# A change to a kernel

A Trainium2 kernel in raw Bass. Each change is traced through the code before it is run; then its result is given, and at the end why.

## The inputs

The reference program's inputs, by name, type and shape:

~~~text
x: float32 [12500, 128]
src: int32 [412500]
dst: int32 [412500]
edge_attr_32: float32 [412500, 32]
edge_weight: float32 [412500]
L0_gnn_w_in: float32 [128, 64]
L0_gnn_b_in: float32 [64]
L0_gnn_w_f1: float32 [32, 64]
L0_gnn_b_f1: float32 [64]
L0_gnn_w_f2: float32 [64, 64]
L0_gnn_b_f2: float32 [64]
L0_gnn_w_o1: float32 [64, 128]
L0_gnn_b_o1: float32 [128]
L0_gnn_w_o2: float32 [128, 128]
L0_gnn_b_o2: float32 [128]
L1_gnn_W: float32 [128, 128]
L1_gnn_b: float32 [128]
L1_gnn_gamma: float32 [128]
L1_gnn_beta: float32 [128]
~~~

## The kernel

This version passes the check below. Parts that the changes do not touch are left out, as marked.

~~~python
from contextlib import ExitStack
import concourse.bass as bass
from concourse import mybir
F32 = mybir.dt.float32
BF16 = mybir.dt.bfloat16
I32 = mybir.dt.int32
U32 = mybir.dt.uint32
ALU = mybir.AluOpType
ACT = mybir.ActivationFunctionType
AX = mybir.AxisListType
P = 128
N, E = 12500, 412500
D, F, R = 128, 64, 32
J = 8
GE = J * P
G = -(-E // GE)
SEEN = G * GE - E
GC = -(-G // P)
# ... lines 19 to 31 left out
def ready(g, depth):
    return g + 1 + depth
# ... lines 34 to 52 left out
class Memory:
    def __init__(self, nc, ctx):
# ... lines 55 to 79 left out
        self.flag_i = sb("flag_i", [1, 1], I32)
# ... lines 81 to 94 left out
        self.work = sb("work", [P, WORK])
# ... lines 96 to 106 left out
def setup(nc, m, io):
    ps, work = m.ps, m.work
# ... lines 109 to 122 left out
    flag_f = work[0:1, 5900:5901]
# ... lines 124 to 128 left out
    with ExitStack() as ctx:
# ... lines 130 to 137 left out
        s_sp, s_fl, s_trash = sem("span_row"), sem("flag_steps"), sem("trash_set")
# ... lines 139 to 147 left out
        def _(sp):
            for name in ("src", "dst"):
                a, t = given[name], ig[name]
                sp.wait_ge(s_pad, 1 if name == "src" else 2)
                full = G // P
                sp.dma_start(t.rearrange("p (c e) -> p c e", c=GC)[:, 0:full, :],
                             a[0:full * P * GE].rearrange("(c p e) -> p c e", p=P, e=GE)).then_inc(s_idx[name], 16)
                rest = G - 1 - full * P
                sp.dma_start(t[0:rest, full * GE:(full + 1) * GE],
                             a[full * P * GE:(G - 1) * GE].rearrange("(p e) -> p e", e=GE)).then_inc(s_idx[name], 16)
                sp.dma_start(t[rest:rest + 1, full * GE + SEEN:(full + 1) * GE],
                             a[(G - 1) * GE:E].rearrange("(p e) -> p e", p=1)).then_inc(s_idx[name], 16)
# ... lines 160 to 246 left out
                                             m.ident[0:ng, 0:ng])
                        t.then_inc(s_cols, 1)
                        n += 1
            pe.wait_ge(s_lim, 4)
            for c in range(GC):
                t = pe.matmul(psM[:, c * P:(c + 1) * P], lim[:, c:c + 1].to_broadcast([P, P]), m.ident[:, :],
                              start=True, stop=True)
            t.then_inc(s_limT, 1)
            pe.transpose(psS[0:1, 0:P], lim[:, 3 * GC:3 * GC + 1], m.ident[:, :]).then_inc(s_limT, 1)
            pe.wait_ge(s_w, 16 * (NW + 1))
            pe.sem_inc(s_h, 2)
            def turn(q, s, turn_):
                pe.wait_ge(s_xb[s], 16 * turn_ + 16)
                pe.wait_ge(s_xTc, free(q))
                for t in range(B):
                    tr = pe.transpose(psT[s][:, NP * t:NP * t + NP], xb[s][:, D * t:D * t + D],
                                      m.ident[0:NP, 0:NP])
                tr.then_inc(s_xT, 1)
                pe.wait_ge(s_xTc, ready(q, 2))
                pe.wait_ge(s_hb, free(q))
                for t in range(B):
                    mm = pe.matmul(psH[s][:, F * t:F * t + F], xT[s][:, NP * t:NP * t + NP], m.w_in_s[:, :],
                                   start=True, stop=True)
                mm.then_inc(s_h, 1)
            over(pe, NB, turn)
        @block.vector
        def _(dve):
            nc.vector.memset(m.w1_s[:, :, :], 0.0)
            nc.vector.memset(m.w2_s[:, :], 0.0)
            nc.vector.memset(m.zeros[:, :], 0.0).then_inc(s_const, 1)
            nc.vector.memset(ig["src"][:, (GC - 1) * GE:GC * GE], PAD_NODE).then_inc(s_pad, 1)
            nc.vector.memset(ig["dst"][:, (GC - 1) * GE:GC * GE], PAD_NODE).then_inc(s_pad, 1)
            nc.vector.memset(m.half[:, :], 0.5)
            nc.vector.memset(m.ones[:, :], 1.0).then_inc(s_const, 1)
            nc.vector.memset(m.split[:, :], 1.0).then_inc(s_const, 1)
            dve.wait_ge(s_const, 3)
            nc.vector.memset(m.split[0:1, :], float(P)).then_inc(s_const, 1)
            for a, name in enumerate(("src", "dst")):
                dve.wait_ge(s_idx[name], 48)
                nc.vector.tensor_copy(fg[name], ig[name]).then_inc(s_fg, 1)
            dve.wait_ge(s_fg, 2)
            v = fg["dst"].rearrange("p (c e) -> p c e", c=GC)
            nc.vector.tensor_reduce(lim[:, 0:GC], v, AX.X, ALU.min).then_inc(s_lim, 1)
            nc.vector.tensor_reduce(lim[:, GC:2 * GC], v, AX.X, ALU.max).then_inc(s_lim, 1)
            dve.wait_ge(s_lim, 2)
            nc.vector.tensor_tensor(lim[:, 2 * GC:3 * GC], lim[:, GC:2 * GC], lim[:, 0:GC],
                                    ALU.subtract).then_inc(s_lim, 1)
            dve.wait_ge(s_lim, 3)
            nc.vector.tensor_reduce(lim[:, 3 * GC:3 * GC + 1], lim[:, 2 * GC:3 * GC], AX.X, ALU.max).then_inc(s_lim, 1)
            n = 0
            for name in ("src", "dst"):
                o = cols[name].rearrange("p (g j) -> p j g", j=J)
                for c in range(GC):
                    ng = P if (c + 1) * P <= GPAD else GPAD - c * P
                    for jh in range(2):
                        dve.wait_ge(s_cols, n + 1)
                        nc.vector.tensor_copy(o[:, 4 * jh:4 * jh + 4, c * P:c * P + ng],
                                              psC[n % 2].rearrange("p (j g) -> p j g", j=4)[:, :, 0:ng]).then_inc(s_colsdone, 1)
                        n += 1
            dve.wait_ge(s_pool, 6)
            dve.wait_ge(s_colsdone, n)
            nc.vector.tensor_scalar(m.srcT[:, :], m.srcF[:, :], m.trash[:, 0:1], None, ALU.subtract).then_inc(s_srcT, 1)
            for n in range(2 * GC):
                name, c = ("src", "dst")[n // GC], n % GC
                piece = ig[name][:, c * GE:(c + 1) * GE]
                if n >= 1:
                    dve.wait_ge(s_hl, n)
                nc.vector.tensor_scalar(hi_i, piece, 7, None, ALU.logical_shift_right).then_inc(s_int, 1)
                nc.vector.tensor_scalar(lo_i, piece, P - 1, None, ALU.bitwise_and).then_inc(s_int, 1)
                dve.wait_ge(s_int, 2 * n + 2)
                if n >= 2:
                    dve.wait_ge(s_hlst[n % 2], 16 * (n // 2))
                nc.vector.tensor_copy(hl[n % 2][:, 0, :], hi_i)
                nc.vector.tensor_copy(hl[n % 2][:, 1, :], lo_i).then_inc(s_hl, 1)
            dve.wait_ge(s_limT, 2)
            nc.vector.tensor_copy(m.base_bc[:, :], psM).then_inc(s_bc, 1)
            nc.vector.tensor_copy(m.base_i[:, :], psM[0:1, :]).then_inc(s_bc, 1)
            nc.vector.tensor_scalar(work[:, 5950:5951], m.trash[:, 0:1], float(TRASH), None, ALU.subtract).then_inc(s_bc, 1)
            dve.wait_ge(s_bc, 3)
            nc.vector.tensor_scalar(m.winid[:, :], m.base_bc[:, :], work[:, 5950:5951], None, ALU.add).then_inc(s_bc, 1)
            nc.vector.tensor_reduce(flag_f, psS[0:1, 0:P], AX.X, ALU.max).then_inc(s_fl, 1)
            dve.wait_ge(s_fl, 1)
            nc.vector.tensor_scalar(m.flag_i[:, :], flag_f, float(P), None, ALU.is_lt).then_inc(s_fl, 1)
            dve.sem_inc(s_hb, 2)
            dve.sem_inc(s_hst[0], 32)
            dve.sem_inc(s_hst[1], 32)
            def bias(q, s, turn):
                dve.wait_ge(s_h, ready(q, 2))
                dve.wait_ge(s_hst[s], 16 * turn + 32)
                nc.vector.tensor_tensor(hb[s].rearrange("p (t f) -> p t f", t=B),
                                        psH[s].rearrange("p (t f) -> p t f", t=B),
                                        m.bin_s[0:NP, :].unsqueeze(1).to_broadcast([NP, B, F]), ALU.add).then_inc(s_hb, 1)
            over(dve, NB, bias)
def filter_layer(nc, m, io):
    ps, work = m.ps, m.work
    def slots(at, width, n=2):
        return [work[:, at + width * s:at + width * s + width] for s in range(n)]
    attr = slots(0, J * R)
    weight = slots(512, J)
    srow = [v[0:2, :].bitcast(BF16) for v in slots(544, GE // 2)]
    drow = [v[0:2, :].bitcast(BF16) for v in slots(1568, GE // 2)]
    hwin = slots(2592, F)
    attrT = work[:, 2720:2976]
    log1p = work[:, 2976:3488]
    relu = work[:, 3488:4000]
    hid = slots(4000, 512)
    pick = slots(5024, J * P)
    same = slots(7072, J * P)
    weighed = work[:, 9120:9632]
    msg = slots(9632, J * F)
    summed = slots(10656, J * F)
    sidx = [v.bitcast(U32) for v in slots(11680, J)]
    earlier = slots(11696, J)
    first = work[:, 11712:11712 + J]
    count = slots(11720, 2)
    gidx = [v.bitcast(U32) for v in slots(11730, J)]
    grow = slots(5024, J * F)
    one_lo = work[:, 6048:6560].bitcast(BF16)
    one_hi = work[:, 6560:6560 + 396].bitcast(BF16)
    dst_i = work[:, 2592:2592 + J].bitcast(I32)
    lo_i = work[:, 2600:2600 + J].bitcast(I32)
    hi_i = work[:, 2608:2608 + J].bitcast(I32)
    lo_f = work[:, 2616:2616 + J]
    hi_f = work[:, 2624:2624 + J]
    NHI = NT // P
    deg_hl = work[0:NHI, 9120:9120 + P]
    degrow = m.arena[0:1, :]
    ps_attr = ps[:, 1, 0:2 * P]
    ps_deg = ps[0:1, 0, 0:P]
    ps_hid = ps[:, 1, :]
    ps_filt = ps[:, 2, :]
    ps_row = ps[:, 3, :]
    ps_sum = ps[:, 4, :]
    ps_src = ps[:, 5:7, :].rearrange("p a b -> p (a b)")
    ps_dst = ps[:, 7, :]
    with ExitStack() as ctx:
        def sem(name):
            return ctx.enter_context(nc.semaphore(name))
        loaded = [sem("group_loaded0"), sem("group_loaded1")]
        gathered = [sem("rows_gathered0"), sem("rows_gathered1")]
        attr_turned, attr_copied, hid_made, ln_made, hid_done = (
            sem("attr_turned"), sem("attr_copied"), sem("hid_made"), sem("ln_made"), sem("hid_done"))
        act_steps = sem("act_steps")
        src_out, dst_out, same_done, pick_done = (
            sem("src_broadcast"), sem("dst_broadcast"), sem("same_done"), sem("pick_done"))
        filt_made, row_picked, weighed_done, msg_done = (
            sem("filter_made"), sem("rows_picked"), sem("weighed_done"), sem("msg_done"))
        sum_made, sum_copied, first_done, idx_done = (
            sem("sum_made"), sem("sum_copied"), sem("first_done"), sem("idx_done"))
        deg_turned, deg_added, gidx_done, pool_turn = (
            sem("deg_turned"), sem("deg_added"), sem("gidx_done"), sem("pool_turn"))
        digits, onehots, deg_counted, deg_stored = (
            sem("dst_digits"), sem("onehots_done"), sem("deg_counted"), sem("deg_stored"))
        deg_final = sem("deg_final")
        block = ctx.enter_context(nc.Block())
        def load(sp, g, s, turn, windows, last=False):
            at = E - GE if last else g * GE
            sp.dma_start(attr[s], io["edge_attr"][bass.ds(at, GE), :].rearrange("(p j) r -> p (j r)", p=P)).then_inc(loaded[s], 16)
            sp.dma_start(weight[s], io["edge_weight"][bass.ds(at, GE)].rearrange("(p j) -> p j", p=P)).then_inc(loaded[s], 16)
            sp.dma_start(srow[s], m.src_hl[bass.ds(g, 1), :, :].rearrange("o t e -> (o t) e")).then_inc(loaded[s], 16)
            if windows:
                sp.dma_start(drow[s], m.dst_hl[bass.ds(g, 1), :, :].rearrange("o t e -> (o t) e")).then_inc(loaded[s], 16)
                base = sp.value_load(m.base_i[0:1, bass.ds(g, 1)], min_val=0, max_val=N)
                sp.dma_start(hwin[s], m.h_tab[bass.ds(base, P), :]).then_inc(loaded[s], 16)
        def loads(windows):
            return 16 * (5 if windows else 3)
        def sync_way(sp, windows):
            load(sp, 0, 0, 0, windows)
            load(sp, 1, 1, 0, windows)
            with sp.Fori(0, (G - 3) // 2) as i:
                for s in range(2):
                    sp.wait_ge(msg_done, 2 * i + s + 2)
                    load(sp, 2 * i + s + 2, s, i + 1, windows)
            sp.wait_ge(msg_done, G - 3 + 2)
            load(sp, G - 1, 0, 0, windows, last=True)
        @block.sync
        def _(sp):
            flag = sp.value_load(m.flag_i[0:1, 0:1], min_val=0, max_val=1)
            with sp.If(flag == 1):
                sync_way(sp, True)
                sp.wait_ge(deg_final, 1)
                sp.dma_start(m.deg_tab.rearrange("(o n) -> o n", o=1), degrow).then_inc(deg_stored, 16)
            with sp.Else():
                sync_way(sp, False)
                sp.wait_ge(deg_final, 1)
                sp.dma_start(m.deg_tab.rearrange("(h l) -> h l", l=P), deg_hl).then_inc(deg_stored, 16)
            sp.wait_ge(deg_stored, 16)
        def pe_front_a(pe, g, s, turn, windows):
            pe.wait_ge(loaded[s], loads(windows) * (turn + 1))
            pe.wait_ge(ln_made, free(g))
            for q in range(2):
                t = pe.transpose(ps_attr[:, P * q:P * q + P], attr[s][:, P * q:P * q + P], m.ident[:, :])
            t.then_inc(attr_turned, 1)
            if windows:
                pick_half(pe, g, s, 0)
            pe.wait_ge(same_done, free(g))
            for q in range(2):
                mm = pe.matmul(ps_src[:, 512 * q:512 * q + 512], m.split[:, :], srow[s][:, 512 * q:512 * q + 512],
                               start=True, stop=True)
            mm.then_inc(src_out, 1)
        def pick_half(pe, g, s, q):
            pe.wait_ge(pick_done, 2 * g + q + 1)
            pe.matmul(ps_dst, m.split[:, :], drow[s][:, 512 * q:512 * q + 512], start=True, stop=True).then_inc(dst_out, 1)
        def pe_front_b(pe, g, s, turn, windows):
            pe.wait_ge(attr_copied, ready(g, 1))
            for q in range(4):
                mm = pe.matmul(ps_hid[:, P * q:P * q + P], m.w1_s[:, q % 2, :], attrT[:, P * (q // 2):P * (q // 2) + P],
                               start=True, stop=True)
            mm.then_inc(hid_made, 1)
            if windows:
                pick_half(pe, g, s, 1)
        def pe_back_a(pe, g, s, turn, windows):
            pe.wait_ge(hid_done, ready(g, 1))
            pe.wait_ge(weighed_done, free(g))
            pe.matmul(ps_filt, m.ones[:, :], m.b2_s[:, :], start=True, stop=False, skip_group_check=True)
            for q in range(J // 2):
                mm = pe.matmul(ps_filt[:, P * q:P * q + P], hid[s][:, P * q:P * q + P], m.w2_s[:, :],
                               start=False, stop=(q == J // 2 - 1), skip_group_check=True)
            mm.then_inc(filt_made, 1)
            if windows:
                pe.wait_ge(pick_done, 2 * g + 3)
                pe.wait_ge(deg_added, free(g))
                for q in range(2):
                    mm = pe.matmul(ps_deg, count[s][:, q:q + 1], m.ident[:, :], start=(q == 0), stop=(q == 1))
                mm.then_inc(deg_turned, 1)
                pe.wait_ge(msg_done, free(g))
                for j in range(J):
                    mm = pe.matmul(ps_row[:, F * j:F * j + F], pick[s][:, P * j:P * j + P], hwin[s][:, :],
                                   start=True, stop=True)
                mm.then_inc(row_picked, 1)
            else:
                pe.wait_ge(onehots, ready(g, 0))
                for j in range(J):
                    mm = pe.matmul(ps_dst[0:NHI, 0:P], one_hi.rearrange("p (j h) -> p j h", j=J)[:, j, :],
                                   one_lo[:, P * j:P * j + P], start=False, stop=False, skip_group_check=True)
                mm.then_inc(deg_counted, 1)
        def pe_back_b(pe, g, s, turn, windows):
            pe.wait_ge(same_done, ready(g, 1))
            pe.wait_ge(msg_done, ready(g, 1))
            pe.wait_ge(sum_copied, free(g))
            for j in range(J):
                mm = pe.matmul(ps_sum[:, F * j:F * j + F], same[s][:, P * j:P * j + P], msg[s][:, F * j:F * j + F],
                               start=True, stop=True)
            mm.then_inc(sum_made, 1)
        def tensor_way(pe, windows):
            def first_(g, s, turn):
                pe_front_a(pe, g, s, turn, windows)
                pe_front_b(pe, g, s, turn, windows)
            def step(g, s, turn):
                n, ns, nturn = g + 1, 1 - s, turn + s
                pe_front_a(pe, n, ns, nturn, windows)
                pe_back_a(pe, g, s, turn, windows)
                pe_front_b(pe, n, ns, nturn, windows)
                pe_back_b(pe, g, s, turn, windows)
            def last(g, s, turn):
                pe_back_a(pe, g, s, turn, windows)
                pe_back_b(pe, g, s, turn, windows)
            pipelined(pe, G, first_, step, last)
        @block.tensor
        def _(pe):
            pe.sem_inc(sum_made, 2)
            pe.sem_inc(row_picked, 2)
            pe.sem_inc(filt_made, 2)
            pe.sem_inc(hid_made, 1)
            pe.sem_inc(deg_counted, 1)
            flag = pe.value_load(m.flag_i[0:1, 0:1], min_val=0, max_val=1)
            with pe.If(flag == 1):
                tensor_way(pe, True)
            with pe.Else():
                pe.matmul(ps_dst[0:NHI, 0:P], m.zeros[0:1, 0:NHI], m.zeros[0:1, 0:P], start=True, stop=False,
                          skip_group_check=True)
                tensor_way(pe, False)
            pe.wait_ge(attr_turned, G)
        def act_front(act, g, s, turn):
            act.wait_ge(attr_turned, ready(g, 0))
            act.wait_ge(hid_made, free(g))
            nc.scalar.copy(attrT, ps_attr).then_inc(attr_copied, 1)
            act.wait_ge(hid_made, ready(g, 1))
            act.wait_ge(hid_done, free(g))
            nc.scalar.activation(log1p, ps_hid, ACT.Abs, bias=m.b1_s[:, 0:1]).then_inc(act_steps, 1)
            nc.scalar.activation(relu, ps_hid, ACT.Relu, bias=m.b1_s[:, 0:1])
            act.wait_ge(act_steps, 2 * g + 1)
            nc.scalar.activation(log1p, log1p, ACT.Exp, scale=-1.0).then_inc(act_steps, 1)
            act.wait_ge(act_steps, 2 * g + 2)
            nc.scalar.activation(log1p, log1p, ACT.Ln, scale=0.5, bias=m.half[:, 0:1]).then_inc(ln_made, 1)
        def act_back(act, g, s, turn):
            act.wait_ge(sum_made, ready(g, 2))
            for k in range(K):
                act.wait_ge(m.agg_added[k], 32 * g + ZEROED - 32)
            nc.scalar.copy(summed[s], ps_sum).then_inc(sum_copied, 1)
        @block.scalar
        def _(act):
            act.sem_inc(attr_copied, 1)
            act.sem_inc(ln_made, 1)
            act.sem_inc(sum_copied, 1)
            def step(g, s, turn):
                act_front(act, g + 1, 1 - s, turn + s)
                act_back(act, g, s, turn)
            pipelined(act, G, lambda g, s, t: act_front(act, g, s, t), step, lambda g, s, t: act_back(act, g, s, t))
        def dve_pick(dve, g, s, q):
            if q == 0:
                dve.wait_ge(row_picked, free(g))
            dve.wait_ge(dst_out, 2 * g + q + 1)
            half = P // 2
            nc.vector.tensor_scalar(pick[s].rearrange("w (j e) -> w e j", j=J)[:, half * q:half * q + half, :],
                                    ps_dst.rearrange("w (e j) -> w e j", j=J), m.winid[:, bass.ds(g, 1)], 0.0,
                                    ALU.is_equal, ALU.add, accum_out=count[s][:, q:q + 1]).then_inc(pick_done, 1)
        def dve_onehots(dve, g, s):
            nc.vector.tensor_copy(dst_i, m.dstF[:, bass.ds(g * J, J)]).then_inc(digits, 1)
            dve.wait_ge(digits, 5 * g + 1)
            nc.vector.tensor_scalar(hi_i, dst_i, 7, None, ALU.logical_shift_right).then_inc(digits, 1)
            nc.vector.tensor_scalar(lo_i, dst_i, P - 1, None, ALU.bitwise_and).then_inc(digits, 1)
            dve.wait_ge(digits, 5 * g + 3)
            nc.vector.tensor_copy(hi_f, hi_i).then_inc(digits, 1)
            nc.vector.tensor_copy(lo_f, lo_i).then_inc(digits, 1)
            dve.wait_ge(digits, 5 * g + 5)
            dve.wait_ge(deg_counted, free(g))
            for one, width, digit in ((one_lo, P, lo_f), (one_hi, NHI, hi_f)):
                last = nc.vector.tensor_tensor(one.rearrange("p (j h) -> p j h", j=J),
                                               m.iota_w[:, 0:width].unsqueeze(1).to_broadcast([P, J, width]),
                                               digit.unsqueeze(2).to_broadcast([P, J, width]), ALU.is_equal)
            last.then_inc(onehots, 1)
        def dve_front_a(dve, g, s, turn, windows):
            if windows:
                dve_pick(dve, g, s, 0)
            else:
                if not isinstance(g, int):
                    dve.wait_ge(msg_done, g)
                nc.vector.tensor_copy(gidx[s], m.dstF[:, bass.ds(g * J, J)]).then_inc(gidx_done, 1)
        def dve_front_b(dve, g, s, turn, windows):
            dve.wait_ge(src_out, ready(g, 0))
            dve.wait_ge(sum_made, free(g))
            for j in range(J):
                mm = nc.vector.scalar_tensor_tensor(same[s][:, P * j:P * j + P], ps_src.rearrange("p (e j) -> p j e", j=J)[:, j, :],
                                                    m.srcF[:, bass.ds(g * J + j, 1)], m.below[:, :], ALU.is_equal, ALU.mult,
                                                    accum_out=earlier[s][:, j:j + 1])
            mm.then_inc(same_done, 1)
            if windows:
                dve_pick(dve, g, s, 1)
            else:
                dve_onehots(dve, g, s)
            dve.wait_ge(same_done, ready(g, 1))
            nc.vector.scalar_tensor_tensor(first, earlier[s], 1.0, m.srcT[:, bass.ds(g * J, J)], ALU.is_equal,
                                           ALU.mult).then_inc(first_done, 1)
            dve.wait_ge(first_done, ready(g, 0))
            for k in range(K):
                dve.wait_ge(m.agg_added[k], 32 * g + ZEROED - 32)
            nc.vector.tensor_scalar(sidx[s], first, m.trash[:, 0:1], None, ALU.add).then_inc(idx_done, 1)
            dve.wait_ge(ln_made, ready(g, 1))
            dve.wait_ge(filt_made, free(g))
            nc.vector.tensor_tensor(hid[s], relu, log1p, ALU.add).then_inc(hid_done, 1)
        def dve_back(dve, g, s, turn, windows):
            dve.wait_ge(filt_made, ready(g, 2))
            nc.vector.tensor_tensor(weighed.rearrange("p (j f) -> p j f", j=J), ps_filt.rearrange("p (j f) -> p j f", j=J),
                                    weight[s].unsqueeze(2).to_broadcast([P, J, F]), ALU.mult).then_inc(weighed_done, 1)
            dve.wait_ge(weighed_done, ready(g, 1))
            if windows:
                dve.wait_ge(row_picked, ready(g, 2))
                rows = ps_row
            else:
                dve.wait_ge(gathered[s], 128 * turn + 128)
                rows = grow[s]
            dve.wait_ge(sum_made, free(g))
            nc.vector.tensor_tensor(msg[s], rows, weighed, ALU.mult).then_inc(msg_done, 1)
            if windows:
                base = dve.value_load(m.base_i[0:1, bass.ds(g, 1)], min_val=0, max_val=N)
                dve.wait_ge(deg_turned, ready(g, 0))
                here = degrow[:, bass.ds(base, P)]
                nc.vector.tensor_tensor(here, here, ps_deg, ALU.add).then_inc(deg_added, 1)
                dve.wait_ge(deg_added, ready(g, 1))
        def vector_way(dve, windows):
            def first_(g, s, turn):
                dve_front_a(dve, g, s, turn, windows)
                dve_front_b(dve, g, s, turn, windows)
            def step(g, s, turn):
                n, ns, nturn = g + 1, 1 - s, turn + s
                dve_front_a(dve, n, ns, nturn, windows)
                dve_back(dve, g, s, turn, windows)
                dve_front_b(dve, n, ns, nturn, windows)
            pipelined(dve, G, first_, step, lambda g, s, t: dve_back(dve, g, s, t, windows))
        @block.vector
        def _(dve):
            dve.sem_inc(hid_done, 1)
            dve.sem_inc(same_done, 1)
            dve.sem_inc(pick_done, 1)
            dve.sem_inc(weighed_done, 1)
            dve.sem_inc(msg_done, 1)
            nc.vector.memset(degrow, 0.0).then_inc(deg_added, 1)
            dve.wait_ge(deg_added, 1)
            flag = dve.value_load(m.flag_i[0:1, 0:1], min_val=0, max_val=1)
            with dve.If(flag == 1):
                vector_way(dve, True)
                dve.sem_inc(deg_final, 1)
            with dve.Else():
                vector_way(dve, False)
                dve.wait_ge(deg_counted, ready(G - 1, 1))
                nc.vector.tensor_copy(deg_hl, ps_dst[0:NHI, 0:P]).then_inc(deg_final, 1)
            dve.wait_ge(deg_final, 1)
        def gather(pool, g, s, turn):
            pool.wait_ge(gidx_done, ready(g, 0))
            if not isinstance(g, int):
                pool.wait_ge(msg_done, g)
            pool.sem_inc(pool_turn, 1)
            for j in range(J):
                nc.gpsimd.indirect_dma_start(
                    out=grow[s][:, F * j:F * j + F], out_offset=None, in_=m.h_tab[:, :],
                    in_offset=bass.IndirectOffsetOnAxis(ap=gidx[s][:, j:j + 1], axis=0)).then_inc(gathered[s], 16)
        def scatter(pool, g, s, turn):
            pool.wait_ge(idx_done, ready(g, 0))
            pool.wait_ge(sum_copied, ready(g, 1))
            for j in range(J):
                k = j % K
                pool.wait_ge(m.agg_added[k], 32 * g + 16 * (j // K) + ZEROED)
                pool.sem_inc(pool_turn, 1)
                nc.gpsimd.indirect_dma_start(
                    out=m.agg_tab[k][:, :], out_offset=bass.IndirectOffsetOnAxis(ap=sidx[s][:, j:j + 1], axis=0),
                    in_=summed[s][:, F * j:F * j + F], in_offset=None,
                    compute_op=ALU.add).then_inc(m.agg_added[k], 16)
        @block.gpsimd
        def _(pool):
            flag = pool.value_load(m.flag_i[0:1, 0:1], min_val=0, max_val=1)
            with pool.If(flag == 1):
                over(pool, G, lambda g, s, turn: scatter(pool, g, s, turn))
            with pool.Else():
                def step(g, s, turn):
                    gather(pool, g + 1, 1 - s, turn + s)
                    scatter(pool, g, s, turn)
                pipelined(pool, G, lambda g, s, t: gather(pool, g, s, t), step, lambda g, s, t: scatter(pool, g, s, t))
            for k in range(K):
                pool.wait_ge(m.agg_added[k], 32 * G + ZEROED)
def layer_norm_stats(nc, dve, m, work_at, steps, waited, base, q, s, mv):
    dve.sem_inc(waited, 1)
    stats = m.work[0:NP, work_at:work_at + 6 * B].rearrange("p (t s) -> p t s", t=B)
    pair = m.work[0:NP, work_at + 6 * B:work_at + 8 * B].rearrange("p (t s) -> p t s", t=B)
    for t in range(B):
        last = nc.vector.bn_stats(stats[:, t, :], m.xs_flat[:, bass.ds(q * (B * D) + t * D, D)])
    last.then_inc(steps, 1)
    dve.wait_ge(steps, base + 1)
    dve.sem_inc(waited, 1)
    for t in range(B):
        last = nc.vector.bn_aggr(pair[:, t, :], stats[:, t, :])
    last.then_inc(steps, 1)
    dve.wait_ge(steps, base + 2)
    nc.vector.tensor_copy(mv[:, bass.ds(q * (2 * B), 2 * B)], pair.rearrange("p t s -> p (t s)")).then_inc(steps, 1)
def node_update(nc, m, io):
    ps, work = m.ps, m.work
    tabs = [work[0:NP, 1024 * s:1024 * s + K * B * F] for s in range(2)]
    agg = [work[0:NP, 2048 + 256 * s:2304 + 256 * s] for s in range(2)]
    aggT = [work[0:F, 2560 + 512 * s:2560 + 512 * s + BW] for s in range(2)]
    log1p = work[:, 3584:3584 + BW]
    relu = work[:, 4096:4096 + BW]
    hid = [work[:, 4608 + 512 * s:4608 + 512 * s + BW] for s in range(2)]
    LN_AT = 5632
    mv = work[0:NP, 5700:5700 + 2 * NC]
    rstd = work[0:NP, 5900:5900 + NC]
    var = work[0:NP, 6000:6000 + NC]
    xT = [work[:, 6144 + 512 * s:6144 + 512 * s + BW] for s in range(2)]
    yb = [work[0:NP, 7168 + 512 * s:7680 + 512 * s] for s in range(2)]
    xn = [work[0:NP, 8192 + 512 * s:8704 + 512 * s] for s in range(2)]
    ps_a = [ps[0:F, s, 0:BW] for s in range(2)]
    ps_h = [ps[:, 2 + s, 0:BW] for s in range(2)]
    ps_o = [ps[0:NP, 4 + s, :] for s in range(2)]
    ps_xT = [ps[:, s, 0:BW] for s in range(2)]
    ps_y = [ps[0:NP, 2 + s, :] for s in range(2)]
    ps_yT = [ps[:, 4 + s, 0:BW] for s in range(2)]
    rows = m.arena[:, 0:N].rearrange("f (p c) -> f c p", c=NC)
    with ExitStack() as ctx:
        def sem(name):
            return ctx.enter_context(nc.semaphore(name))
        deg_in, dinv_steps, dinv_act, dinv_stored = sem("deg_in"), sem("dinv_steps"), sem("dinv_act"), sem("dinv_stored")
        tabs_in = [sem("tables_in0"), sem("tables_in1")]
        y_stored = [sem("y_stored0"), sem("y_stored1")]
        agg_sum, agg_turned, agg_copied = sem("agg_summed"), sem("agg_turned"), sem("agg_copied")
        hid_made, act_steps, ln_made, hid_done = sem("hidden_made"), sem("act_order"), sem("hidden_ln"), sem("hidden_done")
        waited = sem("ln_waited")
        out_made, res_done, steps = sem("out_made"), sem("residual_done"), sem("ln_steps")
        var_done, std_done, rstd_done = sem("var_done"), sem("std_done"), sem("rstd_done")
        x_done, x_turned, xT_copied = sem("x_normed"), sem("x_turned"), sem("xT_copied")
        x_kept, x_seen = sem("x_kept"), sem("x_seen")
# ... lines 726 to 740 left out
                sp.wait_ge(y_scaled, ready(q, 1))
                sp.dma_start(m.y_tab[0:N, :].rearrange("(p c) d -> p (c d)", p=NP)[:, bass.ds(q * (B * D), B * D)],
                             yb[s]).then_inc(y_stored[s], 16)
            over(sp, NB, store)
            sp.wait_ge(y_stored[0], 16 * (NB // 2 + 2))
            sp.wait_ge(y_stored[1], 16 * (NB // 2 + 1))
            sp.wait_ge(dinv_stored, 16)
        @block.tensor
        def _(pe):
            pe.sem_inc(agg_turned, 2)
            pe.sem_inc(hid_made, 2)
            pe.sem_inc(out_made, 2)
            def turn_agg(q, s):
                pe.wait_ge(agg_sum, ready(q, 2))
                pe.wait_ge(agg_copied, free(q))
                for t in range(B):
                    tr = pe.matmul(ps_a[s][:, NP * t:NP * t + NP], agg[s][:, F * t:F * t + F], m.ident[0:NP, 0:NP],
                                   start=True, stop=True)
                tr.then_inc(agg_turned, 1)
            def hidden(q, s):
                pe.wait_ge(agg_copied, ready(q, 2))
                pe.wait_ge(ln_made, free(q))
                pe.matmul(ps_h[s], m.wo1_s[:, :], aggT[s], start=True, stop=True).then_inc(hid_made, 1)
            def output(q, s):
                pe.wait_ge(hid_done, ready(q, 1))
                pe.wait_ge(res_done, free(q))
                pe.matmul(ps_o[s], m.ones[:, 0:NP], m.bo2_s[:, :], start=True, stop=False, skip_group_check=True)
                for t in range(B):
                    mm = pe.matmul(ps_o[s][:, D * t:D * t + D], hid[s][:, NP * t:NP * t + NP], m.wo2_s[:, :],
                                   start=False, stop=(t == B - 1), skip_group_check=True)
                mm.then_inc(out_made, 1)
            def first(q, s, turn):
                turn_agg(q, s)
                hidden(q, s)
            def step(q, s, turn):
                turn_agg(q + 1, 1 - s)
                hidden(q + 1, 1 - s)
                output(q, s)
            pipelined(pe, NB, first, step, lambda q, s, turn: output(q, s))
            pe.sem_inc(x_turned, 2)
            pe.sem_inc(y_made, 2)
            pe.sem_inc(y_turned, 2)
            def turn_x(q, s):
                pe.wait_ge(x_done, ready(q, 0))
                pe.wait_ge(xT_copied, free(q))
                for t in range(B):
                    tr = pe.transpose(ps_xT[s][:, NP * t:NP * t + NP], xn[s][:, D * t:D * t + D],
                                      m.ident[0:NP, 0:NP])
                tr.then_inc(x_turned, 1)
            def times_w(q, s):
                pe.wait_ge(xT_copied, ready(q, 2))
                if not isinstance(q, int):
                    pe.wait_ge(y_scaled, q)
                for t in range(B):
                    mm = pe.matmul(ps_y[s][:, D * t:D * t + D], xT[s][:, NP * t:NP * t + NP], m.W_s[:, :],
                                   start=True, stop=True)
                mm.then_inc(y_made, 1)
            def turn_y(q, s):
                pe.wait_ge(y_scaled, ready(q, 1))
                pe.wait_ge(yT_copied, free(q))
                for t in range(B):
                    tr = pe.transpose(ps_yT[s][:, NP * t:NP * t + NP], yb[s][:, D * t:D * t + D], m.ident[0:NP, 0:NP])
                tr.then_inc(y_turned, 1)
            def first_y(q, s, turn):
                turn_x(q, s)
                times_w(q, s)
            def step_y(q, s, turn):
                turn_x(q + 1, 1 - s)
                times_w(q + 1, 1 - s)
                turn_y(q, s)
            pipelined(pe, NB, first_y, step_y, lambda q, s, turn: turn_y(q, s))
        @block.gpsimd
        def _(pool):
            pool.sem_inc(x_kept, 2)
            def keep(q, s, turn):
                pool.wait_ge(x_done, ready(q, 0))
                pool.sem_inc(x_seen, 1)
                nc.gpsimd.tensor_copy(m.xs_flat[:, bass.ds(q * (B * D), B * D)], xn[s]).then_inc(x_kept, 1)
            over(pool, NB, keep)
        @block.scalar
        def _(act):
            act.wait_ge(dinv_steps, 1)
            nc.scalar.activation(m.dinv[:, :], m.dinv[:, :], ACT.Sqrt).then_inc(dinv_act, 1)
            act.sem_inc(agg_copied, 2)
            act.sem_inc(ln_made, 2)
            def step(q, s, turn):
                act.wait_ge(agg_turned, ready(q, 2))
                act.wait_ge(hid_made, free(q))
                nc.scalar.copy(aggT[s], ps_a[s]).then_inc(agg_copied, 1)
                act.wait_ge(hid_made, ready(q, 2))
                act.wait_ge(hid_done, free(q))
                nc.scalar.activation(log1p, ps_h[s], ACT.Abs, bias=m.bo1_s[:, 0:1]).then_inc(act_steps, 1)
                nc.scalar.activation(relu, ps_h[s], ACT.Relu, bias=m.bo1_s[:, 0:1])
                act.wait_ge(act_steps, 2 * q + 1)
                nc.scalar.activation(log1p, log1p, ACT.Exp, scale=-1.0).then_inc(act_steps, 1)
                act.wait_ge(act_steps, 2 * q + 2)
                nc.scalar.activation(log1p, log1p, ACT.Ln, scale=0.5, bias=m.half[:, 0:1]).then_inc(ln_made, 1)
            over(act, NB, step)
            act.wait_ge(var_done, 1)
            nc.scalar.activation(rstd, var, ACT.Sqrt).then_inc(std_done, 1)
            act.sem_inc(xT_copied, 2)
            act.sem_inc(y_scaled, 1)
            act.sem_inc(y_stored[0], 16)
            act.sem_inc(y_stored[1], 16)
            act.wait_ge(dinv_steps, 2)
            def step_y(q, s, turn):
                act.wait_ge(x_turned, ready(q, 2))
                act.wait_ge(y_made, free(q))
                nc.scalar.copy(xT[s], ps_xT[s]).then_inc(xT_copied, 1)
                act.wait_ge(y_made, ready(q, 2))
                act.wait_ge(y_stored[s], 16 * turn + 16)
                act.wait_ge(y_turned, free(q))
                for t in range(B):
                    last = nc.scalar.activation(yb[s][:, D * t:D * t + D], ps_y[s][:, D * t:D * t + D], ACT.Copy,
                                                scale=m.dinv[:, bass.ds(q * B + t, 1)])
                last.then_inc(y_scaled, 1)
            over(act, NB, step_y)
        @block.vector
        def _(dve):
            dve.sem_inc(agg_sum, 2)
            dve.sem_inc(hid_done, 1)
            dve.sem_inc(res_done, 2)
            dve.wait_ge(deg_in, 16)
            nc.vector.tensor_scalar(m.dinv[:, :], m.dinv[:, :], 1.0, None, ALU.add).then_inc(dinv_steps, 1)
            nc.vector.memset(m.arena[:, N:NT], 0.0)
            dve.wait_ge(dinv_act, 1)
            nc.vector.reciprocal(m.dinv[:, :], m.dinv[:, :]).then_inc(dinv_steps, 1)
            def sum_tables(q, s, turn):
                dve.wait_ge(tabs_in[s], 16 * K * (turn + 1))
                dve.wait_ge(agg_turned, free(q))
                nc.vector.tensor_reduce(agg[s], tabs[s].rearrange("p (k n) -> p n k", k=K), AX.X,
                                        ALU.add).then_inc(agg_sum, 1)
            def add_hidden(q, s, turn):
                dve.wait_ge(ln_made, ready(q, 2))
                dve.wait_ge(out_made, free(q))
                nc.vector.tensor_tensor(hid[s], relu, log1p, ALU.add).then_inc(hid_done, 1)
            def residual(q, s, turn):
                dve.wait_ge(out_made, ready(q, 2))
                here = m.xs_flat[:, bass.ds(q * (B * D), B * D)]
                nc.vector.tensor_tensor(here, here, ps_o[s], ALU.add).then_inc(res_done, 1)
                dve.wait_ge(res_done, ready(q, 2))
                layer_norm_stats(nc, dve, m, LN_AT, steps, waited, 3 * q, q, s, mv)
            def first(q, s, turn):
                sum_tables(q, s, turn)
                add_hidden(q, s, turn)
            def step(q, s, turn):
                sum_tables(q + 1, 1 - s, turn + s)
                add_hidden(q + 1, 1 - s, turn + s)
                residual(q, s, turn)
            pipelined(dve, NB, first, step, residual)
            dve.wait_ge(steps, 3 * NB)
            mvv = mv.rearrange("p (c s) -> p c s", s=2)
            nc.vector.tensor_scalar(var, mvv[:, :, 1], LN_EPS, None, ALU.add).then_inc(var_done, 1)
            dve.wait_ge(std_done, 1)
            nc.vector.reciprocal(rstd, rstd).then_inc(rstd_done, 1)
            dve.wait_ge(rstd_done, 1)
            dve.sem_inc(yT_copied, 2)
            def norm(q, s, turn):
                dve.wait_ge(x_kept, free(q))
                dve.wait_ge(x_turned, free(q))
                for t in range(B):
                    here = m.xs_flat[:, bass.ds(q * (B * D) + t * D, D)]
                    last = nc.vector.tensor_scalar(xn[s][:, D * t:D * t + D], here, mv[:, bass.ds(q * (2 * B) + 2 * t, 1)],
                                                   rstd[:, bass.ds(q * B + t, 1)], ALU.subtract, ALU.mult)
                last.then_inc(x_done, 1)
            def keep_yT(q, s, turn):
# ... lines 907 to 912 left out
def graph_layer(nc, m, io):
    ps, work = m.ps, m.work
# ... lines 915 to 934 left out
    with ExitStack() as ctx:
# ... lines 936 to 942 left out
        sum_made, sum_copied, dstT_done = sem("y_sum_made"), sem("y_sum_copied"), sem("dstT_done")
# ... lines 944 to 966 left out
        def _(pool):
            flag = pool.value_load(m.flag_i[0:1, 0:1], min_val=0, max_val=1)
            with pool.If(flag == 1):
                over(pool, G, lambda g, s, turn: gather(pool, g, s, turn, win_made))
            with pool.Else():
# ... lines 972 to 976 left out
                pipelined(pool, G, lambda g, s, turn: gather(pool, g, s, turn, sum_made), step,
                          lambda g, s, turn: scatter(pool, g, s, turn))
                for k in range(K):
                    pool.wait_ge(m.out_added[k], 32 * G + ZEROED)
                pool.sem_inc(all_added, 1)
            pool.wait_ge(pool_turn, G)
        @block.tensor
        def _(pe):
            pe.sem_inc(win_made, 2)
            pe.sem_inc(sum_made, 2)
            flag = pe.value_load(m.flag_i[0:1, 0:1], min_val=0, max_val=1)
            with pe.If(flag == 1):
# ... lines 989 to 996 left out
                over(pe, G, window)
            with pe.Else():
# ... lines 999 to 1016 left out
                pipelined(pe, G, spread, step, sums)
# ... lines 1018 to 1024 left out
        def _(sp):
            flag = sp.value_load(m.flag_i[0:1, 0:1], min_val=0, max_val=1)
            with sp.If(flag == 0):
# ... lines 1028 to 1032 left out
                with sp.Fori(0, (G - 3) // 2) as i:
                    load(2 * i + 2, 0, None)
                    load(2 * i + 3, 1, None)
                load(G - 1, 0, None)
# ... lines 1037 to 1047 left out
        def _(act):
            flag = act.value_load(m.flag_i[0:1, 0:1], min_val=0, max_val=1)
            with act.If(flag == 0):
# ... lines 1051 to 1056 left out
                over(act, G, copy)
# ... lines 1058 to 1080 left out
        def _(dve):
            dve.sem_inc(win_added, 2)
            dve.sem_inc(same_done, 1)
            flag = dve.value_load(m.flag_i[0:1, 0:1], min_val=0, max_val=1)
            with dve.If(flag == 1):
# ... lines 1086 to 1103 left out
                pipelined(dve, G, front, step, back)
            with dve.Else():
# ... lines 1106 to 1108 left out
                over(dve, G, gfront)
# ... lines 1110 to 1116 left out
            dve.wait_ge(gidx_done, G)
def norm_and_store(nc, m, io):
    ps, work = m.ps, m.work
# ... lines 1120 to 1248 left out
~~~

## The check

Each version is built for the chip and then run in the instruction-level simulator with its race detector on. The run must end, and the outputs must be finite and agree with the reference within bounds. A version can fail by a data race, a semaphore race, a deadlock, NaN or inf, wrong values, a read of memory that it has not written, or a refusal by the build. The simulator fills memory that was never written with NaN and refuses most reads of bytes that still belong to an earlier tile.

## Change 1, to the kernel above

~~~diff
--- before.py
+++ after.py
@@ -326,7 +326,7 @@
             nc.vector.tensor_scalar(m.winid[:, :], m.base_bc[:, :], work[:, 5950:5951], None, ALU.add).then_inc(s_bc, 1)
             nc.vector.tensor_reduce(flag_f, psS[0:1, 0:P], AX.X, ALU.max).then_inc(s_fl, 1)
             dve.wait_ge(s_fl, 1)
-            nc.vector.tensor_scalar(m.flag_i[:, :], flag_f, float(P), None, ALU.is_lt).then_inc(s_fl, 1)
+            nc.vector.tensor_scalar(m.flag_i[:, :], flag_f, 0.0, None, ALU.is_lt).then_inc(s_fl, 1)
             dve.sem_inc(s_hb, 2)
             dve.sem_inc(s_hst[0], 32)
             dve.sem_inc(s_hst[1], 32)
~~~

### Trace

1. One hunk, in `setup`, vector block. The immediate of the `is_lt` that writes `m.flag_i` (I32, [1,1]) goes from `float(P)` = 128.0 to `0.0`. Operand shapes, `flag_f`, `s_fl` and its increment are unchanged.

2. What value results? `lim[:, 2*GC:3*GC]` holds max minus min of `dst` per group, so every entry is at least 0. G = 403, GC = 4, SEEN = 172; rows past group 402 hold only `PAD_NODE`, range 0. The maximum is at least 0, so `flag_f < 0.0` is false and `flag_i` is 0 for any input. It is still written, within `value_load` bounds 0..1. Every engine now takes `Else`, or `If(flag == 0)`, so no engine disagrees about the branch. The question becomes whether the general path is complete.

3. Filter loads: `loads(False)` = 48 and `load` issues three DMAs of 16. Turn 0 needs 48, turn 1 needs 96, group 402 in slot 0 at turn 201 needs 9696 = 202 loads × 48. These agree. `hwin` and `drow` are neither loaded nor read here.

4. Are gather indices overwritten early? `gidx[s]` for a register g waits `msg_done >= g`; with `sem_inc(msg_done, 1)`, value g means group g-2 has been consumed. Group 1 needs 1, already there; group 2 needs group 0; group 402 needs group 400. 403 groups give 402 steps, 201 pairs. The body of `pipelined` is left out. `gather` waits `gidx_done` at g+1 and issues 8 × 16 = 128; the reader waits `128 * turn + 128`. Each slot's next gathers follow its multiply, so no partial count can meet the wait. Closed.

5. Do the general path's buffers overlap live ones? `grow` is 5024..6047, `one_lo` 6048..6559, `one_hi` 6560..6955, all inside the unused `pick` range 5024..7071. `dst_i` through `hi_f` occupy 2592..2631 in unused `hwin`. `same` starts at 7072. `deg_hl` reuses `weighed` at 9120 only after the last `dve_back`, on the same engine; strict FIFO puts that write after the earlier read. Closed.

6. Degree counts: 396 words are 792 bf16 values, so NHI is 99 for J = 8. PE opens `ps_dst[0:NHI, 0:P]` with zeros and `start=True`, then every group adds with `start=False`. The Trainium skill says `first_mm` clears the bits over the bank and written quadrants; the opening matmul covers the same 99 partitions and 128 columns, and nothing else on this path starts a group in bank 7. Later matmuls therefore add. Digits advance by 5 per group, with waits 5g+1, 5g+3, 5g+5. The final wait `ready(G - 1, 1)` is 404 = 1 + 403, so the DVE read of bank 7 follows every PE write.

7. Is there a cycle? DVE `dve_onehots(n)` waits `deg_counted` for group g = n-1. PE reaches that in `pe_back_a(g)` after `pe_front_a(n)`, needing `same_done` of g, `hid_done` of g, `weighed_done` of g-1 and `onehots` of g, all issued earlier by DVE. DVE `dve_back(g)` waits for gathers that Pool issues before `scatter(g)`. `dve_front_b(n)` waits for scatter g-1, which needs `sum_copied` of g-1, from PE and ACT step g-1. None depends on a later instruction. Closed.

8. Values: the gathered row `h_tab[dst]` equals the row the one-hot window would select. The one-hot outer product gives the same degree histogram, stored as `(h l)` instead of a flat row. Group 402 keeps its pads in `dstF`; the definition of `PAD_NODE` and the padded rows of `h_tab` are left out.

9. `graph_layer` has matching branches: PE, Pool and DVE `Else`, and SP and ACT under `flag == 0`. Pool waits `m.out_added[k]` at `32 * G + ZEROED` before `all_added`. Pool's `pool_turn` and DVE's `gidx_done` counts of G are awaited after both branches. The general bodies are mostly left out; no printed count contradicts them.

10. Forecast: the hunk forces a slower, general route rather than breaking a value. The riskiest new access is `grow[s]`, refilled by eight indirect DMAs and closed by `pool.wait_ge(msg_done, g)` and the 128-count wait. The remaining doubt is the unprinted general part of the graph layer and pad rows. A pass is expected.

Verdict before the run: it passes the check (chance of passing: 77 in 100).

### Result

The version failed with a data race.

~~~text
RaceCondition: Single-core race (core 0)
WRITE(work) without proper synchronization with prior op READ(work) which is DVE instruction #8559, but this WRITE is only synchronized with DVE instructions through #8558.
Prior Instruction I-1761 : DVE TensorTensor wait:S[sum_made]>=403 out=[dt.float32@work_set+9632:[[11800, 128], [1, 512]]] in=[dt.float32@work_set+5024:[[11800, 128], [1, 512]], dt.float32@work_set+9120:[[11800, 128], [1, 512]]] op=AluOpType.mult  update:S[msg_done]++1
Current Instruction I-1763 : DVE TensorCopy wait:S[deg_counted]>=404 out=[dt.float32@work_set+9120:[[11800, 99], [1, 128]]] in=[dt.float32@ps_set+3584:[[4096, 99], [1, 128]]]  update:S[deg_final]++1
~~~

## Trying a fix

The prior READ, DVE #8559, is `dve_back`'s multiply into `msg[s]` for group 402, with inputs `grow[0]` at 5024 and `weighed` at 9120. The current WRITE is the copy into `deg_hl`, also at 9120; its `deg_counted>=404` does not cover that multiply. PE raises `deg_counted` in `pe_back_a(402)`, before `pe_back_b(402)` waits for `msg_done`. DVE's own `weighed_done` wait covers only #8558. Step 5 wrongly took queue order as enough. The changed immediate 0.0 selects this branch; the slip was already in it. The copy must wait for the last multiply: `msg_done` reaches 1 + 403 = 404 = `ready(G - 1, 1)`. A wait there keeps the layout and the forced route. Inside the loop, `filt_made` follows the preceding `pe_back_b`, so `weighed` is covered there.

~~~diff
--- before.py
+++ after.py
@@ -641,4 +641,5 @@
                 vector_way(dve, False)
                 dve.wait_ge(deg_counted, ready(G - 1, 1))
+                dve.wait_ge(msg_done, ready(G - 1, 1))
                 nc.vector.tensor_copy(deg_hl, ps_dst[0:NHI, 0:P]).then_inc(deg_final, 1)
             dve.wait_ge(deg_final, 1)
~~~

The wait makes DVE see #8559 complete before `deg_hl` overwrites `weighed`. Its count of 404 is reached by DVE's initial increment and 403 earlier multiplies, none of which depends on the copy, so no deadlock arises. No space or semaphore is added. The remaining risk is a second fault in the general branch of `graph_layer`, mostly left out and reached only after this point; a pass is still the likelier outcome. Chance of passing: 77 in 100.

The patched version failed with a semaphore race.

~~~text
SemaphoreRace: DVE (I-3879) waits for semaphore $104 out_added0 >= 16, which can be met by Pool (I-3133) (incremented it to 16) and also by Pool (I-3135) (incremented it to 48): on hardware the wait may pass after either.
~~~

### A second try, on top of the first

The first fault is gone: the run now reaches a hidden one, in code not printed. DVE I-3879 waits for `out_added0 >= 16`. Pool I-3133 reaches 16 and I-3135 reaches 48, and the wait may pass after either, so 16 does not identify one increment. Likely, the graph layer repeats the filter's wait `32 * g + ZEROED - 32`: at g = 0 with ZEROED = 48 it is 16, a part of the clearing count. The filter's own such waits passed, likely because `agg_added` was already complete before that block. The immediate 0.0 selects this branch. DVE must start its loop with the clearing count complete, so a wait for `ZEROED` on every `m.out_added[k]` goes before `over(dve, G, gfront)`. ACT's `copy` likely carries the same wait, so `over(act, G, copy)` gets it too.

~~~diff
--- before.py
+++ after.py
@@ -1056,4 +1056,6 @@
                         act.wait_ge(m.out_added[k], 32 * g + ZEROED - 32)
                     nc.scalar.copy(summed[s], ps_sum).then_inc(sum_copied, 1)
+                for k in range(K):
+                    act.wait_ge(m.out_added[k], ZEROED)
                 over(act, G, copy)
             with act.Else():
@@ -1108,4 +1110,6 @@
                     indices(dve, g, s, turn, sum_made)
                     same_rows(dve, g, s)
+                for k in range(K):
+                    dve.wait_ge(m.out_added[k], ZEROED)
                 over(dve, G, gfront)
                 dve.sem_inc(tot_added, 1)
~~~

Both Pool increments then precede the loops on DVE and ACT, so the later wait for 16 has no open choice. Scatter increments above `ZEROED` likely follow Pool's own wait for it, as in the filter, and do not race with the new waits. A deadlock would arise if the left-out Pool code reached `ZEROED` only after DVE or ACT progress. That, a different value of `ZEROED`, or another hidden fault in the unprinted branch keeps the forecast moderate. Chance of passing: 66 in 100.

The patched version passed the check.

The run confirms that both reported races are gone with the general route kept; the patched version was not run on a chip. The `msg_done` wait orders the pair itself. The context of the second patch's first hunk shows ACT's wait. DVE's own wait, the value of `ZEROED` and Pool's clearing are left out, so the `ZEROED` waits rest in part on guesses, and the ACT one was not tested alone. If the wait for 16 guards only slot reuse, as the filter's does, no scatter has yet used the slot at group 0 and an early pass does no harm. DVE then need not start its loop with the clearing count complete, as the second try says it must, and the added waits order more than needed.

## Why change 1 failed

The rule comes from the first message: a compute instruction's write needs a completion that covers another compute instruction's prior read, even on one engine. Before the change, the threshold `float(P)` likely kept this run out of `Else`, so neither reported place was reached.

A second rule decides the other fault. For a wait for at least a count, an increment that it did not count is safe when ordered after the wait or after the increments that it counted; here the later Pool increment was ordered after neither.

Chip harm of the first is unclear. The Trainium skill (VectorE: DVE Perf Modes) measures same-engine read-after-write as unsafe; this pair is a write after a read.

The trace in hindsight. Step 5 went wrong. It found the exact overlap, then closed it with "on the same engine; strict FIFO puts that write after the earlier read". Issue order was taken as completion without checking which semaphore covered the read. The skill pages call the VectorE queue strict FIFO, yet the VectorE page also says the drain between operations makes no same-engine read-after-write safe, and the printed kernel itself waits on `weighed_done` between two DVE instructions.

Step 6 correctly counted 404 but only for bank 7; it did not test that wait against `work`. Step 10 consequently named `grow[s]` as the riskiest new access, though it did leave doubt about the unprinted general part of the graph layer, where the second fault showed. Step 9 compared totals there; a total does not show which increments can meet a smaller wait. The branch value in step 2 and the counts in steps 3 and 4 stand.

To carry over. When a change switches a run onto another branch, take each reused scratch range there and find the semaphore that covers its last earlier reader or writer, including one on the same engine. For an access by the same engine, a wait on another engine's count helps only if that increment comes after a wait for that access. Then ask of each wait for at least a count whether every increment that it does not count is ordered after the wait or after the increments that it counts; totals that agree do not show this.
